# A change to a kernel

A Trainium2 kernel in raw Bass. Each change is traced through the code before it is run; then its result is given, and at the end why.

## The reference

~~~python
import numpy as np
import jax
import jax.numpy as jnp
def _softmax(x, axis=-1):
    return jax.nn.softmax(x, axis=axis)
def _gelu(x):
    return jax.nn.gelu(x, approximate=True)
def _silu(x):
    return jax.nn.silu(x)
def _sigmoid(x):
    return jax.nn.sigmoid(x)
def _layernorm(x, axis=-1, eps=1e-05):
    m = jnp.mean(x, axis=axis, keepdims=True)
    v = jnp.var(x, axis=axis, keepdims=True)
    return (x - m) / jnp.sqrt(v + eps)
def _scatter_add(tgt, idx, src, axis=0):
    return tgt.at[idx].add(src)
def _segment_sum(src, seg, n):
    return jax.ops.segment_sum(src, seg, n)
kernel_name = 'mk_macaron_d1_jaxref_r4_7e7b45'
def setup_inputs(seed: int=0):
    np.random.seed(seed)
    _w = jnp.asarray
    def _L0_attn_setup():
        import jax, jax.numpy as jnp
        import numpy as np
        DT = 0.01
        DAMP_MIN = 0.0005
        BATCH, SEQ, D_IN, N_STATE = (16, 512, 256, 128)
        key = jax.random.key(seed)
        k1, k2, k3, k4, k5 = jax.random.split(key, 5)
        u = jax.random.normal(k1, (BATCH, SEQ, D_IN), jnp.float32)
        A_real = jnp.minimum(jax.random.normal(k2, (N_STATE,), jnp.float32) * 0.1 - DAMP_MIN, -DAMP_MIN)
        A_imag = jax.random.normal(k3, (N_STATE,), jnp.float32)
        B = jax.random.normal(k4, (N_STATE, D_IN), jnp.float32) * 0.02
        C = jax.random.normal(k5, (D_IN, N_STATE), jnp.float32) * 0.02
        return {'u': u, 'A_real': A_real, 'A_imag': A_imag, 'B': B, 'C': C}
    _L0_attn_in = _L0_attn_setup()
    def _L0_ffn_setup():
        import jax, jax.numpy as jnp
        import numpy as np
        B, S, D, E, F = (2, 512, 256, 8, 1024)
        key = jax.random.key(seed)
        ks = jax.random.split(key, 4)
        return {'hidden_states': jax.random.normal(ks[0], (B, S, D), dtype=jnp.float32), 'Wr': jax.random.normal(ks[1], (D, E), dtype=jnp.float32) * (1.0 / np.sqrt(D)), 'W1': jax.random.normal(ks[2], (E, D, F), dtype=jnp.float32) * (1.0 / np.sqrt(D)), 'b1': jnp.zeros((E, F), dtype=jnp.float32), 'W2': jax.random.normal(ks[3], (E, F, D), dtype=jnp.float32) * (1.0 / np.sqrt(F)), 'b2': jnp.zeros((E, D), dtype=jnp.float32)}
    _L0_ffn_in = _L0_ffn_setup()
    _d = {'L0_attn_u': _L0_attn_in['u'], 'L0_attn_A_real': _L0_attn_in['A_real'], 'L0_attn_A_imag': _L0_attn_in['A_imag'], 'L0_attn_B': _L0_attn_in['B'], 'L0_attn_C': _L0_attn_in['C'], 'L0_ffn_Wr': _L0_ffn_in['Wr'], 'L0_ffn_W1': _L0_ffn_in['W1'], 'L0_ffn_b1': _L0_ffn_in['b1'], 'L0_ffn_W2': _L0_ffn_in['W2'], 'L0_ffn_b2': _L0_ffn_in['b2']}
    _x0 = _d['L0_attn_u']
    _d['L0_attn_u'] = jax.random.normal(jax.random.fold_in(jax.random.key(seed), 1), (1, 4096, 256), dtype=_x0.dtype)
    del _x0
    return _d
def reference(L0_attn_u, L0_attn_A_real, L0_attn_A_imag, L0_attn_B, L0_attn_C, L0_ffn_Wr, L0_ffn_W1, L0_ffn_b1, L0_ffn_W2, L0_ffn_b2):
    def _L0_attn_ref(u, A_real, A_imag, B, C):
        import jax, jax.numpy as jnp
        import numpy as np
        DT = 0.01
        DAMP_MIN = 0.0005
        BATCH, SEQ, D_IN, N_STATE = (16, 512, 256, 128)
        dt = jnp.float32(DT)
        a = (A_real + 1j * A_imag).astype(jnp.complex64)
        denom = 1.0 - dt / 2 * a
        a_disc = (1.0 + dt / 2 * a) / denom
        B_disc = jnp.sqrt(dt) * B.astype(jnp.complex64) / denom[:, None]
        Bu = jnp.einsum('btd,nd->tbn', u, B_disc)
        def step(h, bu_t):
            h = a_disc * h + bu_t
            return (h, h)
        h0 = jnp.zeros((u.shape[0], a.shape[0]), jnp.complex64)
        _, hs = jax.lax.scan(step, h0, Bu)
        y = jnp.einsum('tbn,dn->btd', hs.real, C)
        return y
    def _L0_ffn_ref(hidden_states, Wr, W1, b1, W2, b2):
        import jax, jax.numpy as jnp
        import numpy as np
        B, S, D, E, F = (2, 512, 256, 8, 1024)
        b, s, d = hidden_states.shape
        e = Wr.shape[1]
        x = hidden_states.reshape(b * s, d)
        router_logits = x @ Wr
        router_probs = jax.nn.softmax(router_logits, axis=-1)
        expert_idx = jnp.argmax(router_probs, axis=-1)
        p_max = jnp.max(router_probs, axis=-1, keepdims=True)
        def expert_mlp(w1, bb1, w2, bb2):
            h = jax.nn.gelu(x @ w1 + bb1, approximate=False)
            return h @ w2 + bb2
        outs = jax.vmap(expert_mlp)(W1, b1, W2, b2)
        onehot = jax.nn.one_hot(expert_idx, e, dtype=x.dtype)
        next_states = jnp.einsum('te,etd->td', onehot, outs)
        out = p_max * next_states
        return out.reshape(b, s, d)
    x = L0_attn_u
    x = x + 0.5 * _L0_ffn_ref(_layernorm(x, axis=-1), L0_ffn_Wr, L0_ffn_W1, L0_ffn_b1, L0_ffn_W2, L0_ffn_b2)
    x = x + _L0_attn_ref(_layernorm(x, axis=-1), L0_attn_A_real, L0_attn_A_imag, L0_attn_B, L0_attn_C)
    x = x + 0.5 * _L0_ffn_ref(_layernorm(x, axis=-1), L0_ffn_Wr, L0_ffn_W1, L0_ffn_b1, L0_ffn_W2, L0_ffn_b2)
    return x
_drawn_inputs = setup_inputs
def setup_inputs(seed=0):
    import zlib
    import numpy as np
    out = dict(_drawn_inputs(seed))
    spreads = {'L0_ffn_b1': (0.0, 0.279), 'L0_ffn_b2': (0.0, 0.1)}
    factors = {}
    for name, (base, spread) in spreads.items():
        noise = np.random.default_rng([zlib.crc32(name.encode()), seed]).standard_normal(out[name].shape)
        drawn = base * np.exp(spread * noise) if base else spread * noise
        out[name] = jnp.asarray(drawn.astype(out[name].dtype))
    for name, factor in factors.items():
        out[name] = (out[name] * factor).astype(out[name].dtype)
    return out
~~~

## The kernel

This version passes the check below. Parts that the changes do not touch are left out, as marked.

~~~python
from contextlib import ExitStack
import concourse.bass as bass
from concourse import mybir
F32 = mybir.dt.float32
F16 = mybir.dt.float16
BF16 = mybir.dt.bfloat16
I32 = mybir.dt.int32
U32 = mybir.dt.uint32
U8 = mybir.dt.uint8
ALU = mybir.AluOpType
ACT = mybir.ActivationFunctionType
AX = mybir.AxisListType.X
ABSMAX = bass.bass_isa.ReduceOp.absmax
P = 128
T = 4096
D = 256
DC = D // P
E = 8
F = 1024
FC = F // P
N = 128
NJ = T // P
CH = 512
CT = CH // P
NC = T // CH
NT = NJ + E - 1
NTE = NT + NT % 2
XS = 6
XW = D + 8
YW = D + E + 1
GR = 8
RING = 6
EPS = 1e-5
DT = 0.01
BIG = 8192.0
HALF = T / 2.0
SX = 2.0 ** 10
TOP = 2.0 ** 14
HB = float(D)
EXPONENT = 0x7F800000
TINY = 1e-30
WE = DC * F
WB = 2 * WE * 2
LAG = 4
NW = 2 * E
OGR = 4
WARM = 42
KEEP = 16
class Chain:
    def __init__(self, engine, sem):
        self.engine, self.sem, self.n = engine, sem, 0
    def link(self, instruction):
        instruction.then_inc(self.sem, 1)
        self.n += 1
        self.engine.wait_ge(self.sem, self.n)
def macaron(nc, A):
    u, out = A["L0_attn_u"][0], A["out"][0]
    x1_dram = nc.dram_tensor("x_after_ffn1", [T, XW], F32, kind="Internal").ap()
    rec_dram = {ph: nc.dram_tensor(f"records_{ph}", [T, 4], F32, kind="Internal").ap() for ph in (1, 2)}
    x2_dram = nc.dram_tensor("x_after_ssm", [T, D], F32, kind="Internal").ap()
    ctx = ExitStack()
    with ctx:
        def sb(name, shape, dt=F32):
            return ctx.enter_context(nc.sbuf_tensor(name, shape, dt))
        def sem(name):
            return ctx.enter_context(nc.semaphore(name))
        ARENA = 15872
        big = sb("weights_arena", [P, 2 * E * WB + 4 * ARENA], U8)
        iota_r = sb("iota_r", [P, P])
        part = sb("part", [P, 1])
        part_i = sb("part_i", [P, 1], I32)
        iota_i = sb("iota_i", [P, P], I32)
        ident = sb("ident", [P, P])
        upto = sb("upto", [P, P], BF16)
        mark = sb("mark", [P, P], BF16)
        ones = sb("ones", [P, P], BF16)
        one = sb("one", [P, 1])
# ... lines 78 to 96 left out
        wmag = bound[:, 0:NW]
        wscale = sb("wscale", [P, NW])
        gtop = sb("gtop", [P, 1])
        gall = sb("gall", [P, NW + E])
        xscale = sb("xscale", [P, E])
# ... lines 102 to 118 left out
        eid = sb("eid", [P, NT], I32)
        def view(at, *shape, dt=F32):
            size = 1
            for s in shape:
                size *= s
            words = size // 2 if dt in (F16, BF16) else size
            assert at + words <= ARENA
            a = big[:, 2 * E * WB + 4 * at:2 * E * WB + 4 * (at + words)].bitcast(dt)
            names = "abcd"[:len(shape)]
            if len(shape) == 1:
                return a
            return a.rearrange("p (" + " ".join(names) + ") -> p " + " ".join(names),
                               **{n: s for n, s in zip(names, shape)})
        xall = view(0, NC, CT, D)
        xt = [view(8192 + k * DC * CH, DC, CH) for k in range(2)]
# ... lines 134 to 147 left out
        og = [view(6144 + k * XW, XW) for k in range(OGR)]
        xg = [view(8192 + k * D, D) for k in range(RING)]
        xng = [view(9728 + k * D, D) for k in range(2)]
        xts = [view(10240 + k * 256, 2, DC, P, dt=F16) for k in range(2)]
        xs = [view(k * CT * XW, CT, XW) for k in range(XS)]
        uns = [view(6336 + k * CT * D, CT, D) for k in range(2)]
        uts = [view(8384 + k * DC * CH, DC, CH) for k in range(2)]
# ... lines 155 to 161 left out
        psum = ctx.enter_context(nc.psum_tensor("banks", [P, 8, 512], F32))
        bank = [psum[:, k, :] for k in range(8)]
# ... lines 164 to 167 left out
        iota_done = sem("iota_done")
# ... lines 169 to 204 left out
        S = {}
        for ph in (1, 2):
            S[ph] = {k: sem(f"{k}_{ph}") for k in (
                "diff exps onehot counts rec_ready rec_stored pos row rowused sorted_sb owned b2in xn turned "
                "xt_hi xt m1 gelu h_hi hsplit m2 o_chain o").split()}
            S[ph]["gath"] = [sem(f"gath{k}_{ph}") for k in range(RING)]
            S[ph]["scat"] = [sem(f"scat{k}_{ph}") for k in range(RING)]
        sx0 = [sem(f"s_load0_{i}") for i in range(CT)]
        sx = [sem(f"s_load{k}") for k in range(XS)]
        s_store = [sem(f"s_store{k}") for k in range(XS)]
        s_un, s_ut, s_uts, s_g, s_in, s_hr, s_y, s_x2 = (
# ... lines 216 to 219 left out
        x1_chunks = x1_dram.rearrange("(p n i) d -> n p i d", p=P, i=CT)
        x2_chunks = x2_dram.rearrange("(p n i) d -> n p i d", p=P, i=CT)
        def in_slot(k):
            return len(range(k, NT, RING))
        def loads(n):
            return n // XS + (n % XS > 0)
        def weight_parts(e, which):
            a = big[:, (2 * e + which) * WB:(2 * e + which + 1) * WB].bitcast(F16)
            if which == 0:
                a = a.rearrange("p (h w) -> p h w", h=2)
            else:
                a = a.rearrange("p (f h d) -> p h f d", f=FC, h=2)
            return a[:, 0], a[:, 1]
        def raw(e, which):
            a = big[:, (2 * e + which + LAG) * WB:(2 * e + which + LAG + 1) * WB].bitcast(F32)
            return a if which == 0 else a.rearrange("p (f d) -> p f d", f=FC)
        namef = view(15104, 2, 2, NJ)
        braw = view(14336, D)
        craw = view(14592, DC, N)
        b1raw = view(14848, P)[0:E * FC]
        araw = sb("araw", [P, 2])
        NPAR = 6
        block = ctx.enter_context(nc.Block())
        @block.sync
        def _(sp):
            def load_x(c):
                sp.dma_start(xall[:, c], u_chunks[c]).then_inc(xload[c], 16)
            load_x(0)
            sp.dma_start(wr[:], A["L0_ffn_Wr"].rearrange("(c p) e -> p c e", p=P)).then_inc(par_in, 16)
            sp.dma_start(araw[:, 0:1], A["L0_attn_A_real"].unsqueeze(1)).then_inc(par_in, 16)
            sp.dma_start(araw[:, 1:2], A["L0_attn_A_imag"].unsqueeze(1)).then_inc(par_in, 16)
            sp.dma_start(braw, A["L0_attn_B"]).then_inc(par_in, 16)
            sp.dma_start(craw, A["L0_attn_C"].rearrange("(c p) n -> p c n", p=P)).then_inc(par_in, 16)
            sp.dma_start(b1raw, A["L0_ffn_b1"].rearrange("e (c p) -> (e c) p", p=P)).then_inc(par_in, 16)
            for c in (1, 2):
                load_x(c)
            for e in range(E):
                for c in {1: (3, 4, 5), 2: (6, 7)}.get(e, ()):
                    load_x(c)
                if e >= E - 2:
                    sp.wait_ge(a_t, (e - E + 3) * NC // 2)
                    sp.wait_ge(a_stats, (e - E + 3) * NC // 2)
                for which, W in enumerate((W1, W2)):
                    at = (2 * e + which + LAG) * WB
                    sp.dma_start(big[:, at:at + WB].bitcast(F32).rearrange("p (c f) -> p c f", c=W.shape[2]), W[e]) \
                        .then_inc(wload[2 * e + which], 16)
            def load_b2(ph):
                sp.wait_ge(S[ph]["sorted_sb"], 2)
                if ph == 1:
                    sp.wait_ge(w_lo, 2 * (E - 2) + 2)
                else:
                    for k in range(XS):
                        sp.wait_ge(s_store[k], 16 * len(range(k, NC, XS)))
                sp.dma_start(b2b, A["L0_ffn_b2"].rearrange("e d -> (e d)").partition_broadcast(P)) \
                    .then_inc(S[ph]["b2in"], 16)
            def store_records(ph):
                sp.wait_ge(S[ph]["rec_ready"], 1)
                sp.dma_start(rec_dram[ph].rearrange("(p j) k -> p j k", p=P), records[:]).then_inc(S[ph]["rec_stored"], 16)
            store_records(1)
            load_b2(1)
            for k in range(RING):
                sp.wait_ge(S[1]["scat"][k], 16 * in_slot(k))
            for i in range(CT):
                sp.dma_start(xs[0][:, i, :], x1_chunks[0][:, i, :]).then_inc(sx0[i], 16)
            for i in range(CT):
                sp.wait_ge(sx0[i], 16)
            for c in range(1, XS):
                sp.dma_start(xs[c], x1_chunks[c]).then_inc(sx[c], 16)
            for c in range(NC):
                sp.wait_ge(s_x2, c + 1)
                sp.dma_start(x2_chunks[c], xs[c % XS][:, :, 0:D]).then_inc(s_store[c % XS], 16)
                new = c + XS
                if new < NC:
                    sp.wait_ge(s_store[new % XS], 16 * (new // XS))
                    sp.wait_ge(s_sq, c * CT + CT)
                    sp.dma_start(xs[new % XS], x1_chunks[new]).then_inc(sx[new % XS], 16)
            store_records(2)
            load_b2(2)
            for k in range(RING):
                sp.wait_ge(S[2]["scat"][k], 16 * in_slot(k))
        @block.gpsimd
        def _(pool):
            chain = Chain(pool, pool_chain)
            pool.iota(iota_i[:], [[1, P]], base=0, channel_multiplier=0).then_inc(iota_done, 1)
            pool.iota(part_i[:], [[0, 1]], base=0, channel_multiplier=1).then_inc(iota_done, 1)
            pool.memset(mhalf[:], -0.5).then_inc(iota_done, 1)
            pool.wait_ge(iota_done, 3)
            pool.wait_ge(rho_in, 1)
            pool.tensor_tensor(ev[:, 13:14], ev[:, 12:13], mhalf[:, 0:1], ALU.pow).then_inc(rho_out, 1)
            pool.wait_ge(a_ve, 1)
            chain.link(pool.tensor_tensor(rstd, xve, mhalf[:], ALU.pow))
            pool.tensor_tensor(shift, xneg, rstd, ALU.mult).then_inc(a_nb, 1)
            def ffn(ph, src, dst):
                s = S[ph]
                table = src
                pool.wait_ge(s["sorted_sb"], 1)
                if ph == 2:
                    for k in range(XS):
                        pool.wait_ge(s_store[k], 16 * len(range(k, NC, XS)))
                def fetch(q):
                    k = q % RING
                    if q >= RING:
                        pool.wait_ge(s["o"], q - RING + 1)
                    for to, source, index in ((xg[k], table, 0), (recf[:, k, :], rec_dram[ph], 2 - ph)):
                        if q == 0 and to is not xg[0]:
                            pool.wait_ge(s["sorted_sb"], 2)
                            pool.wait_ge(s["rec_stored"], 16)
                        pool.indirect_dma_start(to, None, source, bass.IndirectOffsetOnAxis(
                            ap=sorti[:, q, index:index + 1].bitcast(U32), axis=0)).then_inc(s["gath"][k], 16)
                def scatter(q):
                    pool.wait_ge(s["o"], q + 1)
                    o = og[q % OGR] if ph == 1 else og[q % OGR][:, 0:D]
                    if ph == 1:
                        pool.wait_ge(o_stat, q + 1)
                    pool.indirect_dma_start(dst, bass.IndirectOffsetOnAxis(ap=sorti[:, q, 2:3].bitcast(U32), axis=0),
                                            o, None, bounds_check=T - 1, oob_is_err=False) \
                        .then_inc(s["scat"][q % RING], 16)
                for q in range(RING):
                    fetch(q)
                for q in range(NT):
                    scatter(q)
                    if q + RING < NT:
                        fetch(q + RING)
            ffn(1, u, x1_dram)
            for c in range(NC):
                pool.wait_ge(s_ve, c + 1)
                pool.tensor_tensor(rstd[:, c * CT:(c + 1) * CT], ve1[:], mhalf[:, 0:CT], ALU.pow).then_inc(s_pow, 1)
            for some in (slice(0, (NC - 2) * CT), slice((NC - 2) * CT, NJ)):
                pool.wait_ge(s_sq, some.stop)
                chain.link(pool.tensor_scalar(ve2[:, some], ssq[:, some], 1.0 / D, EPS, ALU.mult, ALU.add))
                chain.link(pool.tensor_tensor(rstd[:, some], ve2[:, some], mhalf[:, some], ALU.pow))
                pool.tensor_tensor(shift[:, some], nm2[:, some], rstd[:, some], ALU.mult).then_inc(s_rstd, 1)
            ffn(2, x2_dram, out)
        @block.scalar
        def _(act):
            def turned_x(c):
                act.wait_ge(a_t, c + 1)
                if c >= 2:
                    act.wait_ge(a_lg, c - 1)
                for d in range(DC):
                    last = act.copy(xt[c % 2][:, d, :], bank[2 * (c % 2) + d][:])
                last.then_inc(a_xt, 1)
            def row_sums(e, which):
                act.wait_ge(wload[2 * e + which], 16)
                src = raw(e, which)
                to = dump if which == 0 else dump.rearrange("p (f d) -> p f d", f=FC)
                n = 2 * e + which
                if n:
                    act.wait_ge(w_sum, n)
                act.activation(to, src, ACT.Abs, accum_out=wsum[:, n:n + 1]).then_inc(w_sum, 1)
            def high_part(e, which):
                hi, lo = weight_parts(e, which)
                n = 2 * e + which
                act.wait_ge(w_sc, e + 1)
                if e >= 2:
                    act.wait_ge(w_lo, n - LAG + 1)
                act.activation(hi, raw(e, which), ACT.Copy, scale=wscale[:, n:n + 1]).then_inc(w_hi, 1)
            def odds(ph):
                act.wait_ge(S[ph]["diff"], 1)
                act.activation(rts[ph][:, E * NJ:2 * E * NJ], rts[ph][:, 0:E * NJ], ACT.Exp).then_inc(S[ph]["exps"], 1)
# ... lines 380 to 405 left out
            def ffn(ph):
                s = S[ph]
                act.activation(spare[:], mhalf[:, 0:1], ACT.Gelu)
                act.wait_ge(s["owned"], 1)
                act.wait_ge(inv_done, 1)
                def norm(q):
                    if q >= 2:
                        act.wait_ge(s["turned"], q - 1)
                    act.wait_ge(s["gath"][q % RING], q // RING * 32 + 32)
                    act.activation(xng[q % 2], xg[q % RING], ACT.Identity, bias=recf[:, q % RING, 0:1],
                                   scale=recf[:, q % RING, 1:2]).then_inc(s["xn"], 1)
                experts = {}
                def high_x(q):
                    e = experts[q] = act.value_load(eid[0:1, q:q + 1], min_val=0, max_val=E - 1)
                    act.wait_ge(s["turned"], q + 1)
                    if q >= 2:
                        act.wait_ge(s["m1"], q * 2 - 2)
                    act.activation(xts[q % 2][:, 0], bank[6 + q % 2][:, 0:DC * P].rearrange("p (c t) -> p c t", c=DC), ACT.Copy,
                                   scale=xscale[:, bass.ds(e, 1)]).then_inc(s["xt_hi"], 1)
                norm(0)
                norm(1)
                high_x(0)
                for q in range(NT):
                    if q + 2 < NT:
                        norm(q + 2)
                    if q + 1 < NT:
                        high_x(q + 1)
                    e = experts[q]
                    for half in range(2):
                        act.wait_ge(s["m1"], q * 2 + half + 1)
                        if half == 0 and q >= 2:
                            act.wait_ge(s["hsplit"], q * 2 - 2)
                        for f in range(half * 4, half * 4 + 4):
                            src = bank[2 * (q % 2) + half][:, (f % 4) * P:(f % 4 + 1) * P]
                            last = act.activation(hb[q % 2][:, f, :], src, ACT.Gelu,
                                                  bias=b1t[:, bass.ds(e * FC + f, 1)], scale=inv1[:, bass.ds(e, 1)])
                        last.then_inc(s["gelu"], 1)
            ffn(1)
            act.activation(spare[:], mhalf[:, 0:1], ACT.Exp)
            for c in range(-2, NC + 1):
# ... lines 446 to 454 left out
                if n < NC:
# ... lines 456 to 459 left out
                    for i in range(CT):
                        j = n * CT + i
                        act.activation(uns[n % 2][:, i, :], x[:, i, 0:D], ACT.Identity, bias=shift[:, j:j + 1],
                                       scale=rstd[:, j:j + 1]).then_inc(s_un, 1)
                b = c - 1
                if 0 <= b < NC:
# ... lines 466 to 476 left out
        def _(dve):
            chain = Chain(dve, dve_chain)
            link = chain.link
            dve.wait_ge(iota_done, 2)
            dve.tensor_copy(iota_r[:], iota_i[:])
            link(dve.tensor_copy(part[:], part_i[:]))
            dve.memset(onesf, 1.0)
            dve.tensor_scalar(ident[:], iota_r[:], part[:], None, ALU.is_equal).then_inc(const_done, 1)
            dve.tensor_scalar(upto[:], iota_r[:], part[:], -1.0, ALU.is_le, ALU.mult)
            dve.tensor_scalar(mark[:], iota_r[:], part[:], BIG, ALU.is_equal, ALU.mult)
            dve.memset(ones[:], 1.0)
            dve.memset(one[:], 1.0)
            dve.tensor_scalar(rev[:], iota_r[:, 0:E], -1.0, float(E), ALU.mult, ALU.add)
            dve.tensor_scalar(tiles_at[:], iota_r[:, 0:NTE], float(P), BIG, ALU.mult, ALU.add)
# ... lines 491 to 499 left out
            def entry_stats(c):
                dve.wait_ge(xload[c], 16)
                for i in range(CT):
                    last = dve.bn_stats(xstat[:, c * CT + i, :], xall[:, c, i, :])
                last.then_inc(a_stats, 1)
                dve.wait_ge(a_stats, c + 1)
                for i in range(CT):
                    last = dve.bn_aggr(xmv[:, c * CT + i, :], xstat[:, c * CT + i, :])
                return last
            def weight_scales(e):
                two = slice(2 * e, 2 * e + 2)
                dve.wait_ge(w_sum, 2 * e + 2)
                link(dve.tensor_scalar(wsum[:, two], wsum[:, two], TINY, 1.0 / TOP, ALU.max, ALU.mult))
                link(dve.tensor_scalar(wmag[:, two].bitcast(I32), wsum[:, two].bitcast(I32), EXPONENT, None,
                                       ALU.bitwise_and))
                dve.reciprocal(wscale[:, two], wmag[:, two]).then_inc(w_sc, 1)
            def low_part(e, which):
                hi, lo = weight_parts(e, which)
                n = 2 * e + which
                dve.wait_ge(w_hi, n + 1)
                dve.scalar_tensor_tensor(lo, raw(e, which), wscale[:, n:n + 1], hi, ALU.mult, ALU.subtract) \
                    .then_inc(w_lo, 1)
# ... lines 522 to 556 left out
            def double(n):
                c0, s0 = turn[:, 0, 0:n], turn[:, 1, 0:n]
                cn, sn = turn[:, 0, n - 1:n], turn[:, 1, n - 1:n]
                dve.tensor_scalar(back[:, 0, 0:n], s0, sn, None, ALU.mult)
                link(dve.tensor_scalar(back[:, 1, 0:n], c0, sn, None, ALU.mult))
                dve.scalar_tensor_tensor(turn[:, 0, n:2 * n], c0, cn, back[:, 0, 0:n], ALU.mult, ALU.subtract)
                link(dve.scalar_tensor_tensor(turn[:, 1, n:2 * n], s0, cn, back[:, 1, 0:n], ALU.mult, ALU.add))
            def readout(part):
                col_a, col_b, how = (0, 1, ALU.subtract) if part == 0 else (1, 0, ALU.add)
                tmp = angle[:, part, :]
                link(dve.tensor_scalar(tmp, turn[:, col_b, :], col(15), None, ALU.mult))
                link(dve.scalar_tensor_tensor(back[:, part, :], turn[:, col_a, :], col(14), tmp, ALU.mult, how))
            def bounds_up():
                dve.wait_ge(g_t, 1)
                link(dve.tensor_reduce(gtop[0:NW + E, :], bank[7][0:NW + E, 0:P], AX, ALU.max))
                dve.tensor_scalar(gbc[0:NW + E, :], onesf[0:NW + E, :], gtop[0:NW + E, :], None, ALU.mult) \
                    .then_inc(g_max, 1)
            def product_scales():
# ... lines 575 to 579 left out
                link(dve.tensor_scalar(hpow[:].bitcast(I32), hpow[:].bitcast(I32), EXPONENT, None, ALU.bitwise_and))
                link(dve.scalar_tensor_tensor(inv2[:], of(gall, 1), 1.0 / TOP, hpow[:], ALU.mult, ALU.mult))
                link(dve.reciprocal(gall[:], gall[:]))
                link(dve.scalar_tensor_tensor(xscale[:], of(wmag, 0), SX, of(gall, 0), ALU.mult, ALU.mult))
                dve.scalar_tensor_tensor(hscale[:], of(wmag, 1), TOP, of(gall, 1), ALU.mult, ALU.mult)
                link(dve.reciprocal(hpow[:], hpow[:]))
                dve.tensor_tensor(hscale[:], hscale[:], hpow[:], ALU.mult).then_inc(inv_done, 1)
# ... lines 587 to 590 left out
            def places(ph):
                at = rts[ph]
                return (*(at[:, E * NJ * k:E * NJ * (k + 1)] for k in range(3)), at[:, 768:896].bitcast(BF16), at[:, 896:1153],
                        *(at[:, 1160 + NJ * k:1160 + NJ * (k + 1)] for k in range(3)),
                        *(at[:, 1256 + E * k:1256 + E * (k + 1)] for k in range(5)),
                        *(at[:, 1296 + NJ * k:1296 + NJ * (k + 1)].bitcast(F16).rearrange("p (j k) -> p j k", k=2)
                          for k in range(2)))
# ... lines 598 to 611 left out
            def route_odds(ph):
                diff = placed[ph][0]
                dve.wait_ge(a_nb if ph == 1 else s_rstd, ph)
                dve.tensor_tensor(je(diff), je(diff), over_e(rstd), ALU.mult).then_inc(S[ph]["diff"], 1)
# ... lines 616 to 637 left out
            def pairs(a, n, m):
                return a.unsqueeze(2).to_broadcast([P, n, m // 2, 2])
            def all_pairs(a, n):
                return a.rearrange("p (m k) -> p m k", k=2).unsqueeze(1).to_broadcast([P, n, a.shape[1] // 2, 2])
            def route_tiles(ph):
                s = S[ph]
                pos, slot2, tile2 = placed[ph][7], placed[ph][13], placed[ph][14]
                posi, sloti = placed[ph][5].bitcast(I32), placed[ph][6].bitcast(I32)
                both = lambda a: a.unsqueeze(2).to_broadcast([P, NJ, 2])
                link(dve.tensor_copy(posi, pos))
                link(dve.tensor_scalar(sloti, posi, P - 1, None, ALU.bitwise_and))
                dve.tensor_copy(slot2, both(sloti))
                link(dve.tensor_tensor(tile2, both(pos), both(sloti), ALU.subtract))
                by_pair = lambda a: a.rearrange("p j (m k) -> p j m k", k=2)
                link(dve.tensor_tensor(by_pair(q1), all_pairs(tiles_at[:], NJ), pairs(tile2, NJ, NTE), ALU.is_equal))
                dve.tensor_tensor(by_pair(sval), by_pair(q1), pairs(names[:, ph - 1], NJ, NTE), ALU.mult).then_inc(s["pos"], 1)
            def route_rows(ph, g):
                slot2 = placed[ph][13]
                rows = slice(GR * g, GR * g + GR)
                dve.tensor_tensor(onerow[:, rows, :].rearrange("p j (m k) -> p j m k", k=2), all_pairs(slots[:], GR),
                                  pairs(slot2[:, rows], GR, P), ALU.is_equal).then_inc(S[ph]["row"], 1)
            def route_owners(ph):
                ends = placed[ph][10]
                ntc = view(12288, NT, E)
                link(dve.scalar_tensor_tensor(ntc, iota_r[:, 0:NT].unsqueeze(2).to_broadcast([P, NT, E]), float(P),
                                              ends.unsqueeze(1).to_broadcast([P, NT, E]), ALU.mult, ALU.is_ge))
                eidf = view(12800, NT)
                link(dve.tensor_reduce(eidf, ntc, AX, ALU.add))
                dve.tensor_scalar(eid[:], eidf, float(E - 1), None, ALU.min).then_inc(S[ph]["owned"], 1)
            def route_weigh(ph):
                s = S[ph]
                exps = placed[ph][1]
                dve.wait_ge(s["exps"], 1)
                link(dve.tensor_reduce(halfp, je(exps), AX, ALU.add))
                link(dve.reciprocal(halfp, halfp))
                dve.tensor_scalar(halfp, halfp, 0.5, None, ALU.mult).then_inc(s["rec_ready"], 1)
            def route_sorted(ph):
                s = S[ph]
# ... lines 676 to 678 left out
                link(dve.tensor_scalar(above, name, 0.0, None, ALU.is_gt))
                dve.scalar_tensor_tensor(sorti[:, :, 0], name, HALF, above, ALU.add, ALU.subtract).then_inc(s["sorted_sb"], 1)
                dve.tensor_scalar(empty, name, 0.0, BIG, ALU.is_equal, ALU.mult)
                dve.wait_ge(s["sorted_sb"], 1)
# ... lines 683 to 687 left out
            def ffn(ph):
                s = S[ph]
                dve.wait_ge(s["sorted_sb"], 2)
                dve.wait_ge(s["owned"], 1)
                experts = {}
                def split_x(q):
                    e = experts[q] = dve.value_load(eid[0:1, q:q + 1], min_val=0, max_val=E - 1)
                    src = bank[6 + q % 2][:, 0:DC * P].rearrange("p (c t) -> p c t", c=DC)
                    sc = xscale[:, bass.ds(e, 1)]
                    dve.wait_ge(s["xt_hi"], q + 1)
                    dve.scalar_tensor_tensor(xts[q % 2][:, 1], src, sc, xts[q % 2][:, 0], ALU.mult, ALU.subtract) \
                        .then_inc(s["xt"], 1)
                def split_h(q):
                    sc = hscale[:, bass.ds(experts[q], 1)]
                    if q >= 2:
                        dve.wait_ge(s["m2"], q - 1)
                    for half in range(2):
                        f = slice(4 * half, 4 * half + 4)
                        dve.wait_ge(s["gelu"], q * 2 + half + 1)
                        dve.tensor_scalar(hs[q % 2][:, 0, f, :], hb[q % 2][:, f, :], sc, None, ALU.mult) \
                            .then_inc(s["h_hi"], 1)
                        dve.wait_ge(s["h_hi"], q * 2 + half + 1)
                        dve.scalar_tensor_tensor(hs[q % 2][:, 1, f, :], hb[q % 2][:, f, :], sc,
                                                 hs[q % 2][:, 0, f, :], ALU.mult, ALU.subtract).then_inc(s["hsplit"], 1)
                def result(q):
                    e = experts[q]
                    if q == 0:
                        dve.wait_ge(s["b2in"], 16)
                    dve.wait_ge(s["m2"], q + 1)
                    if q >= OGR:
                        dve.wait_ge(s["scat"][(q - OGR) % RING], (q - OGR) // RING * 16 + 16)
                    o, acc = og[q % OGR], bank[4 + q % 2]
                    i2 = inv2[:, bass.ds(e, 1)]
                    dve.scalar_tensor_tensor(o[:, 0:D], acc[:, 0:D], i2, b2b[:, bass.ds(e * D, D)], ALU.mult, ALU.add) \
                        .then_inc(s["o_chain"], 1)
                    dve.wait_ge(s["o_chain"], q + 1)
                    dve.scalar_tensor_tensor(o[:, 0:D], o[:, 0:D], recf[:, q % RING, 2:3], xg[q % RING], ALU.mult, ALU.add) \
                        .then_inc(s["o"], 1)
                    if ph == 1:
                        dve.wait_ge(s["o"], q + 1)
                        dve.bn_stats(o[:, D:D + 6], o[:, 0:D]).then_inc(o_stat, 1)
                split_x(0)
                split_x(1)
                split_h(0)
                for q in range(NT):
                    if q + 2 < NT:
                        split_x(q + 2)
                    if q + 1 < NT:
                        split_h(q + 1)
                    result(q)
                    if ph == 1:
                        if 8 <= q < 17:
                            double(1 << (q - 8))
# ... lines 741 to 797 left out
            ffn(1)
            def first_moments(n):
                tokens = slice(n * CT, (n + 1) * CT)
                if n == 0:
                    for i in range(CT):
                        dve.wait_ge(sx0[i], 16)
                else:
                    dve.wait_ge(sx[n % XS], 16 * loads(n))
                for i in range(CT):
                    last = dve.bn_aggr(mv1[:, n * CT + i, :], xs[n % XS][:, i, D:D + 6])
                last.then_inc(s_mv, 1)
                dve.wait_ge(s_mv, n + 1)
                if n >= 1:
                    dve.wait_ge(s_pow, n)
                dve.tensor_scalar(ve1[:], mv1[:, tokens, 1], EPS, None, ALU.add).then_inc(s_ve, 1)
            def first_scales(n):
                tokens = slice(n * CT, (n + 1) * CT)
                dve.wait_ge(s_pow, n + 1)
                dve.scalar_tensor_tensor(shift[:, tokens], mv1[:, tokens, 0], -1.0, rstd[:, tokens], ALU.mult, ALU.mult) \
                    .then_inc(s_nb, 1)
                dve.wait_ge(s_ve, n + 1)
                dve.tensor_tensor(std1[:, tokens], ve1[:], rstd[:, tokens], ALU.mult).then_inc(s_std, 1)
            first_moments(0)
            first_scales(0)
            for i in range(CT):
                dve.wait_ge(s_ut, i + 1)
                dve.tensor_copy(uts[0][:, :, i * P:(i + 1) * P], bank[4 + i][:, 0:DC * P].rearrange("p (c t) -> p c t", c=DC)) \
                    .then_inc(s_uts, 1)
            first_moments(1)
            for c in range(NC + 1):
                if c < NC:
                    m, z = mod[c % 2], zz[c % 2]
                    dve.wait_ge(s_g, c + 1)
                    dve.tensor_tensor(m, bank[2].unsqueeze(1).to_broadcast([P, 2, CH]), turn[:], ALU.mult).then_inc(s_in, 1)
                    if c == 0:
                        first_scales(1)
                    dve.wait_ge(s_in, c + 1)
                    dve.tensor_tensor_scan(z[:, 0, :], rho[:].to_broadcast([P, CH]), m[:, 0, :], state[:, 0:1],
                                           ALU.mult, ALU.add).then_inc(s_zr, 1)
# ... lines 837 to 886 left out
        def _(pe):
# ... lines 888 to 896 left out
            def turn_rows(src, banks, done):
                for d in range(DC):
                    for i in range(CT):
                        last = pe.transpose(banks[d][:, i * P:(i + 1) * P], src[:, i, d * P:(d + 1) * P], ident[:])
                last.then_inc(done, 1)
            def route_logits(src, by, dst, done):
                for i in range(CT):
                    for d in range(DC):
                        last = pe.matmul(dst[:, i * E:(i + 1) * E], src[:, d, i * P:(i + 1) * P], by[:, d, :],
                                         start=(d == 0), stop=(d == DC - 1))
                last.then_inc(done, 1)
            def entry_turn(c):
                pe.wait_ge(xload[c], 16)
                if c >= 2:
                    pe.wait_ge(a_xt, c - 1)
                turn_rows(xall[:, c], bank[2 * (c % 2):2 * (c % 2) + 2], a_t)
# ... lines 913 to 924 left out
            def largest_bounds():
                pe.wait_ge(g_in, 1)
                pe.transpose(bank[7][0:NW + E, 0:P], bound[:], ident[:]).then_inc(g_t, 1)
                pe.wait_ge(g_max, 1)
                pe.matmul(bank[7][:, 256:256 + NW + E], gbc[0:NW + E, :], ident[0:NW + E, 0:NW + E], start=True,
                          stop=True).then_inc(g_all, 1)
# ... lines 931 to 951 left out
            def ffn(ph):
                s = S[ph]
                def turn_tile(q):
                    pe.wait_ge(s["xn"], q + 1)
                    if q >= 2:
                        pe.wait_ge(s["xt"], q - 1)
                    for d in range(DC):
                        last = pe.transpose(bank[6 + q % 2][:, d * P:(d + 1) * P], xng[q % 2][:, d * P:(d + 1) * P],
                                            ident[:])
                    last.then_inc(s["turned"], 1)
                def weights_of(q):
                    return pe.snap(pe.value_load(eid[0:1, q:q + 1], min_val=0, max_val=E - 1) * (2 * WB))
                def product1(q, w):
                    pe.wait_ge(s["xt"], q + 1)
                    for half in range(2):
                        acc = bank[2 * (q % 2) + half]
                        if q >= 2:
                            pe.wait_ge(s["gelu"], q * 2 - 3 + half)
                        blocks = [[big[:, bass.ds(w + 2 * (wpart * WE + d * F + f * P), 2 * P)].bitcast(F16)
                                   for wpart in range(2) for d in range(DC)] for f in range(4 * half, 4 * half + 4)]
                        for block_of in blocks[0] + blocks[1] + blocks[2] + blocks[3]:
                            pe.lower_ap(block_of, for_matmul_weights=True)
                        for f, weights in enumerate(blocks):
                            n = 0
                            for wpart in range(2):
                                for d in range(DC):
                                    for xpart in range(2 - wpart):
                                        last = pe.matmul(acc[:, f * P:(f + 1) * P], weights[wpart * DC + d],
                                                         xts[q % 2][:, xpart, d, :], start=(n == 0), stop=(n == 5))
                                        n += 1
                        last.then_inc(s["m1"], 1)
                def product2(q, w):
                    acc = bank[4 + q % 2][:, 0:D]
# ... lines 985 to 1060 left out
INPUTS = ("L0_attn_u L0_attn_A_real L0_attn_A_imag L0_attn_B L0_attn_C L0_ffn_Wr L0_ffn_W1 L0_ffn_b1 L0_ffn_W2 "
          "L0_ffn_b2").split()
def kernel(**inputs):
    import concourse.bacc as bacc
    import numpy as np
    from concourse.bass_utils import run_bass_kernel_spmd
    nc = bacc.Bacc("TRN2", target_bir_lowering=False, num_devices=1)
    arrays = {name: np.ascontiguousarray(inputs[name]) for name in INPUTS}
    aps = {name: nc.dram_tensor(name, a.shape, F32, kind="ExternalInput").ap() for name, a in arrays.items()}
    aps["out"] = nc.dram_tensor("out", (1, T, D), F32, kind="ExternalOutput").ap()
    macaron(nc, aps)
    return run_bass_kernel_spmd(nc, [arrays], core_ids=[0]).results[0]["out"]
~~~

## The check

Each version is built for the chip and then run in the instruction-level simulator with its race detector on. The run must end, and the outputs must be finite and agree with the reference within bounds. A version can fail by a data race, a semaphore race, a deadlock, NaN or inf, wrong values, a read of memory that it has not written, or a refusal by the build. The simulator fills memory that was never written with NaN and refuses most reads of bytes that still belong to an earlier tile.

## Change 1, to the kernel above

~~~diff
--- before.py
+++ after.py
@@ -69,8 +69,8 @@
         iota_r = sb("iota_r", [P, P])
         part = sb("part", [P, 1])
         part_i = sb("part_i", [P, 1], I32)
-        iota_i = sb("iota_i", [P, P], I32)
         ident = sb("ident", [P, P])
+        ident_h = sb("ident_h", [P, P], F16)
         upto = sb("upto", [P, P], BF16)
         mark = sb("mark", [P, P], BF16)
         ones = sb("ones", [P, P], BF16)
@@ -148,6 +148,7 @@
         og = [view(6144 + k * XW, XW) for k in range(OGR)]
         xg = [view(8192 + k * D, D) for k in range(RING)]
         xng = [view(9728 + k * D, D) for k in range(2)]
+        halves = [view(10752 + k * D, 2, D, dt=F16) for k in range(2)]
         xts = [view(10240 + k * 256, 2, DC, P, dt=F16) for k in range(2)]
         xs = [view(k * CT * XW, CT, XW) for k in range(XS)]
         uns = [view(6336 + k * CT * D, CT, D) for k in range(2)]
@@ -206,7 +207,7 @@
         for ph in (1, 2):
             S[ph] = {k: sem(f"{k}_{ph}") for k in (
                 "diff exps onehot counts rec_ready rec_stored pos row rowused sorted_sb owned b2in xn turned "
-                "xt_hi xt m1 gelu h_hi hsplit m2 o_chain o").split()}
+                "rows xt m1 gelu h_hi hsplit m2 o_chain o").split()}
             S[ph]["gath"] = [sem(f"gath{k}_{ph}") for k in range(RING)]
             S[ph]["scat"] = [sem(f"scat{k}_{ph}") for k in range(RING)]
         sx0 = [sem(f"s_load0_{i}") for i in range(CT)]
@@ -221,6 +222,8 @@
         x2_chunks = x2_dram.rearrange("(p n i) d -> n p i d", p=P, i=CT)
         def in_slot(k):
             return len(range(k, NT, RING))
+        def turned_x(q):
+            return bank[6 + q % 2][:, 0:D].bitcast(F16).rearrange("p (h c t) -> p h c t", h=2, c=DC)
         def loads(n):
             return n // XS + (n % XS > 0)
         def weight_parts(e, which):
@@ -234,6 +237,7 @@
             a = big[:, (2 * e + which + LAG) * WB:(2 * e + which + LAG + 1) * WB].bitcast(F32)
             return a if which == 0 else a.rearrange("p (f d) -> p f d", f=FC)
         namef = view(15104, 2, 2, NJ)
+        iota_i = view(15232, P, dt=I32)
         braw = view(14336, D)
         craw = view(14592, DC, N)
         b1raw = view(14848, P)[0:E * FC]
@@ -300,7 +304,7 @@
         @block.gpsimd
         def _(pool):
             chain = Chain(pool, pool_chain)
-            pool.iota(iota_i[:], [[1, P]], base=0, channel_multiplier=0).then_inc(iota_done, 1)
+            pool.iota(iota_i, [[1, P]], base=0, channel_multiplier=0).then_inc(iota_done, 1)
             pool.iota(part_i[:], [[0, 1]], base=0, channel_multiplier=1).then_inc(iota_done, 1)
             pool.memset(mhalf[:], -0.5).then_inc(iota_done, 1)
             pool.wait_ge(iota_done, 3)
@@ -410,27 +414,22 @@
                 act.wait_ge(inv_done, 1)
                 def norm(q):
                     if q >= 2:
-                        act.wait_ge(s["turned"], q - 1)
+                        act.wait_ge(s["rows"], q - 1)
                     act.wait_ge(s["gath"][q % RING], q // RING * 32 + 32)
                     act.activation(xng[q % 2], xg[q % RING], ACT.Identity, bias=recf[:, q % RING, 0:1],
                                    scale=recf[:, q % RING, 1:2]).then_inc(s["xn"], 1)
-                experts = {}
                 def high_x(q):
-                    e = experts[q] = act.value_load(eid[0:1, q:q + 1], min_val=0, max_val=E - 1)
-                    act.wait_ge(s["turned"], q + 1)
+                    norm(q)
                     if q >= 2:
-                        act.wait_ge(s["m1"], q * 2 - 2)
-                    act.activation(xts[q % 2][:, 0], bank[6 + q % 2][:, 0:DC * P].rearrange("p (c t) -> p c t", c=DC), ACT.Copy,
-                                   scale=xscale[:, bass.ds(e, 1)]).then_inc(s["xt_hi"], 1)
-                norm(0)
-                norm(1)
-                high_x(0)
+                        act.wait_ge(s["turned"], q - 1)
+                    act.wait_ge(s["xn"], 2 * q + 1)
+                    act.activation(halves[q % 2][:, 0, :], xng[q % 2], ACT.Copy, scale=SX).then_inc(s["xn"], 1)
+                for q in range(3):
+                    high_x(q)
                 for q in range(NT):
-                    if q + 2 < NT:
-                        norm(q + 2)
-                    if q + 1 < NT:
-                        high_x(q + 1)
-                    e = experts[q]
+                    if q + 3 < NT:
+                        high_x(q + 3)
+                    e = act.value_load(eid[0:1, q:q + 1], min_val=0, max_val=E - 1)
                     for half in range(2):
                         act.wait_ge(s["m1"], q * 2 + half + 1)
                         if half == 0 and q >= 2:
@@ -478,12 +477,13 @@
             chain = Chain(dve, dve_chain)
             link = chain.link
             dve.wait_ge(iota_done, 2)
-            dve.tensor_copy(iota_r[:], iota_i[:])
+            dve.tensor_copy(iota_r[:], iota_i)
             link(dve.tensor_copy(part[:], part_i[:]))
             dve.memset(onesf, 1.0)
             dve.tensor_scalar(ident[:], iota_r[:], part[:], None, ALU.is_equal).then_inc(const_done, 1)
             dve.tensor_scalar(upto[:], iota_r[:], part[:], -1.0, ALU.is_le, ALU.mult)
             dve.tensor_scalar(mark[:], iota_r[:], part[:], BIG, ALU.is_equal, ALU.mult)
+            dve.tensor_scalar(ident_h[:], iota_r[:], part[:], None, ALU.is_equal)
             dve.memset(ones[:], 1.0)
             dve.memset(one[:], 1.0)
             dve.tensor_scalar(rev[:], iota_r[:, 0:E], -1.0, float(E), ALU.mult, ALU.add)
@@ -690,13 +690,16 @@
                 dve.wait_ge(s["sorted_sb"], 2)
                 dve.wait_ge(s["owned"], 1)
                 experts = {}
-                def split_x(q):
+                def split_rows(q):
+                    dve.wait_ge(s["xn"], 2 * q + 2)
+                    dve.scalar_tensor_tensor(halves[q % 2][:, 1, :], xng[q % 2], SX, halves[q % 2][:, 0, :], ALU.mult,
+                                             ALU.subtract).then_inc(s["rows"], 1)
+                def copy_x(q):
                     e = experts[q] = dve.value_load(eid[0:1, q:q + 1], min_val=0, max_val=E - 1)
-                    src = bank[6 + q % 2][:, 0:DC * P].rearrange("p (c t) -> p c t", c=DC)
-                    sc = xscale[:, bass.ds(e, 1)]
-                    dve.wait_ge(s["xt_hi"], q + 1)
-                    dve.scalar_tensor_tensor(xts[q % 2][:, 1], src, sc, xts[q % 2][:, 0], ALU.mult, ALU.subtract) \
-                        .then_inc(s["xt"], 1)
+                    dve.wait_ge(s["turned"], q + 1)
+                    if q >= 2:
+                        dve.wait_ge(s["m1"], q * 2 - 2)
+                    dve.tensor_scalar(xts[q % 2], turned_x(q), xscale[:, bass.ds(e, 1)], None, ALU.mult).then_inc(s["xt"], 1)
                 def split_h(q):
                     sc = hscale[:, bass.ds(experts[q], 1)]
                     if q >= 2:
@@ -726,14 +729,19 @@
                     if ph == 1:
                         dve.wait_ge(s["o"], q + 1)
                         dve.bn_stats(o[:, D:D + 6], o[:, 0:D]).then_inc(o_stat, 1)
-                split_x(0)
-                split_x(1)
+                split_rows(0)
+                split_rows(1)
+                copy_x(0)
+                copy_x(1)
+                split_rows(2)
                 split_h(0)
                 for q in range(NT):
                     if q + 2 < NT:
-                        split_x(q + 2)
+                        copy_x(q + 2)
                     if q + 1 < NT:
                         split_h(q + 1)
+                    if q + 3 < NT:
+                        split_rows(q + 3)
                     result(q)
                     if ph == 1:
                         if 8 <= q < 17:
@@ -952,12 +960,12 @@
             def ffn(ph):
                 s = S[ph]
                 def turn_tile(q):
-                    pe.wait_ge(s["xn"], q + 1)
+                    pe.wait_ge(s["rows"], q + 1)
                     if q >= 2:
                         pe.wait_ge(s["xt"], q - 1)
-                    for d in range(DC):
-                        last = pe.transpose(bank[6 + q % 2][:, d * P:(d + 1) * P], xng[q % 2][:, d * P:(d + 1) * P],
-                                            ident[:])
+                    for half in range(2):
+                        for d in range(DC):
+                            last = pe.transpose(turned_x(q)[:, half, d, :], halves[q % 2][:, half, d * P:(d + 1) * P], ident_h[:])
                     last.then_inc(s["turned"], 1)
                 def weights_of(q):
                     return pe.snap(pe.value_load(eid[0:1, q:q + 1], min_val=0, max_val=E - 1) * (2 * WB))
~~~

### Trace

1. The hunks, in order:
- Tensors: `iota_i` (512 B) goes and `ident_h` (F16, 256 B) comes in.
- Arena: `halves` at words 10752 + k*256.
- Semaphores: key `xt_hi` becomes `rows`.
- Helper `turned_x(q)` reads bank 6/7 as F16 [P,2,2,128]. `iota_i` is a view at 15232.
- Pool: iota writes the view.
- ACT: `norm` waits `rows`. `high_x` writes `halves[..,0]` from `xng` with SX, counting `xn` twice per tile. `experts` goes and the prologue covers three tiles.
- DVE: the iota copy reads the view and `ident_h` is written. `split_x` becomes `split_rows` and `copy_x`, with a new loop order.
- PE: four F16 transposes replace two F32 ones.

2. Space and views. The tensors shrink by 256 B. `halves` is 2*256 F16 = 256 words each, so it covers 10752..11264. `xts` ends at 10240 + 512 = 10752, so the two abut. `iota_i` covers 15232..15360; `namef` ends at 15104 + 128 = 15232, and the arena is 15872 words. The printed views do not overlap these; `ntc` starts at 12288. Lines 134-147 and 155-161, with other views, are left out. DVE reads `iota_i` after `iota_done` >= 2. That semaphore has three producers, all on Pool. The memset is third on that queue, which the Trainium skill calls strict FIFO, and the wait of 2 with its order is the same as before.

3. Name shadowing. ACT defines its own `turned_x(c)`. Does ACT's `ffn` call the outer helper? No: `high_x` uses only `xng` and `halves`. The printed DVE and PE bodies define no such name, so they get the outer one.

4. Transpose legality. Input, identity and output are all F16. The view is 256 fp32 words = 512 halves, 1 KiB within a 2 KiB bank. The Trainium skill's PSUM page says a 2-byte transpose writes pairs as one word, right for unit step, even runs and 4-byte starts. The starts are bytes 0, 256, 512 and 768 with runs of 128, so each element lands properly. Such transposes overwrite and never accumulate, so the clearing of bits by the next one is harmless. DVE reads the halves from PSUM and writes F16 to SBUF; a narrow read there is legal.

5. Is `ident_h` written before PE reads it? It follows the `const_done` instruction, so that semaphore does not cover it. The first reader, `turn_tile(0)`, waits `rows` >= 1. That increment comes from DVE's `split_rows(0)`, far later on the in-order DVE queue and past many `link` waits. This closes.

6. Counts of `xn`. Tile 0: norm gives 1, `wait_ge(s["xn"], 1)`, copy gives 2, DVE waits 2. Tile 10: norm gives 21, ACT waits 21, copy gives 22, DVE waits 22. Tile 38 ends at 78. All increments are on ACT, and the copy waits on its norm.
Reuse of `xng[0]` at q=2: norm waits `rows` >= 1, which is the DVE read of tile 0, itself after the ACT copy. Reuse of `halves[0]` at q=2: `turned` >= 1, so the transposes of tile 0 are finished. DVE's low write at q=2 waits `xn` >= 6 and inherits that order.

7. Banks 6/7 and `xts`. `turn_tile(2)` waits `xt` >= 1, after `copy_x(0)` has read bank 6. `copy_x(2)` waits `turned` >= 3 and `m1` >= 2, both halves of `product1(0)`, before rewriting `xts[0]`. `product1` waits `xt` >= q+1, and `xt` now covers both parts. No unordered pair appears.

8. Progress. Prologue: `high_x(2)` waits `rows` >= 1 and `turned` >= 1, met by `split_rows(0)` and `turn_tile(0)`. ACT at q=0 runs `high_x(3)`, needing `rows` >= 2 and `turned` >= 2; the prologue gives both. DVE at q=0: `copy_x(2)` needs `turned` 3, hence `split_rows(2)`, already issued before the loop. `split_h(1)` needs `gelu` 4, from ACT at q=1, and that trip's `high_x(4)` needs `rows` >= 3, already given, and `turned` >= 3. `split_rows(3)` follows. PE's `turn_tile(3)` therefore needs `product1(1)` to be earlier on PE. The PE tile loop is left out; no printed line breaks this. In the last trips the guards q+3 < 39 and q+2 < 39 make tile 38 once each.

9. Numbers. How many factors of SX does the x operand now carry? ACT writes `halves[..,0]` with `scale=SX`, and DVE subtracts from `xng*SX`, so both parts hold x*2^10. `copy_x` multiplies by `xscale[:, bass.ds(e, 1)]`. The printed line for it is unchanged: `scalar_tensor_tensor(xscale[:], of(wmag, 0), SX, of(gall, 0), ALU.mult, ALU.mult)`, after `reciprocal(gall)`. So `xscale` is wmag*SX/gmax and has SX in it already. Before the change it multiplied unscaled x from PSUM; now it multiplies x*SX. No hunk touches `xscale`, `SX` or `inv1`.

10. Size of the result. For W1, each partition's absolute sum covers 2048 values of spread 1/16, about 2048*0.8/16 = 102. Divided by 2^14 it is about 0.0062, whose exponent is 2^-8. All partitions sit near that, so wmag/gmax is 1 nearly everywhere and `xscale` is 1024. (`of` and part of `product_scales` are left out; the transpose, max and broadcast of `bound` show that `gall` holds the maxima.) The bound supports this: a normalised row is at most sqrt(256) = 16, and 16*2^10 = 2^14 = TOP.
With both factors, x = 1 becomes 2^20 = 1048576, against an fp16 maximum of 65504. Every |x| above about 0.0625 overflows in the high part, so nearly all of `xts` is inf with mixed signs. `product1` then adds +inf and -inf, giving NaN in its first accumulation, and gelu carries it into `hb`, `o` and x1. Were the write to saturate instead, values would be badly wrong.

11. Weighing. The orderings that were traced close; the left-out PE loop and arena views leave a small risk. The double SX is certain on every schedule and met at tile 0 of phase 1. The forecast is inf, then NaN, from the fp16 write in `copy_x`; wrong finite values are the lesser alternative.

Verdict before the run: it produces NaN or inf (chance of passing: 4 in 100).

### Result

The version produced NaN or inf.

~~~text
NonfiniteError: weights_arena has 15558 nonfinite elements, 94.95849609375%
~~~

## Trying a fix

Steps 9 and 10 found it: SX in `halves` and again in `xscale`. 15558 is 94.958% of 16384, one 128 by 128 F16 block of `weights_arena`, likely of `xts`. The repair must apply SX once; keeping it before the F16 split spares the low part, so it leaves `xscale`.

~~~diff
--- before.py
+++ after.py
@@ -581,5 +581,5 @@
                 link(dve.scalar_tensor_tensor(inv2[:], of(gall, 1), 1.0 / TOP, hpow[:], ALU.mult, ALU.mult))
                 link(dve.reciprocal(gall[:], gall[:]))
-                link(dve.scalar_tensor_tensor(xscale[:], of(wmag, 0), SX, of(gall, 0), ALU.mult, ALU.mult))
+                link(dve.scalar_tensor_tensor(xscale[:], of(wmag, 0), 1.0, of(gall, 0), ALU.mult, ALU.mult))
                 dve.scalar_tensor_tensor(hscale[:], of(wmag, 1), TOP, of(gall, 1), ALU.mult, ALU.mult)
                 link(dve.reciprocal(hpow[:], hpow[:]))
~~~

`xts` returns to x*2^10*wmag/gmax, at most 2^14 in size, so F16 holds it and the unchanged `inv1` still fits the product. The ratio is a power of two, so rescaling the split halves is exact outside subnormals. Counts and space do not change. The remaining risk is a fault the NaN hid: a left-out view under `halves` or `iota_i`, a left-out use of `xscale`, or the order of the left-out PE loop. Chance of passing: 88 in 100.

The patched version passed the check.

The patched version passed, so its outputs agree with the reference within the bounds, and neither the orderings nor the views moved by the change failed in the simulator; it was not run on a chip. The patch cures the fault. It gives up no overlap and no part of the change. Leaving `xscale` alone and writing `halves` without SX would also apply the factor once, with a low part nearer the F16 subnormals; no run tested that.

## Why change 1 failed

The rule comes from the code's arithmetic and the fp16 range: every factor up to an F16 write counts, and the total has to stay SX*wmag/gmax, which `inv1` was made for. Before the change `xng` reached the banks unscaled, and `xscale` was the only place that applied SX.

A chip would be harmed too (not run): whether the write gives inf or saturates, the values are lost.

The trace in hindsight. The forecast of the trace was right, and by the real cause. Step 9 decided it by asking how many factors of SX the operand carries, and step 10 turned that into an overflow above 0.0625, which the reported share bears out. Step 10 overstates one point: "nearly all of `xts` is inf" holds only for the high half. The low part of `halves` is at most about 2^-11 of the high part, so times 1024 it stays finite in `xts[q % 2][:, 1]`. Step 10 assumed what `of` and the left-out part of `product_scales` do; the share in the message supports wmag/gmax being 1 on nearly all partitions for the expert of that block. Its path through gelu to `hb`, `o` and x1 was likely not reached, if the check of an operand stopped the run first. The saturation doubt is settled for the simulator only. Step 8 left the PE tile loop open; the pass of the patched version closes that there, since the run ended. No second fault showed.

To carry over. When a change adds or moves a scaling ahead of an fp16 write, multiply out every factor up to that write, including precomputed scales that no hunk touches, and compare the largest value with 65504.
